# Two-layer decoder with scan, LSTM, attention and routed expert feed-forward

A Trainium2 kernel in raw Bass, and a series of changes to it. Each change is traced through the code, then its result is given.

The kernel runs a decoder over 16 sequences of 512 positions and 256 features, in units of four sequences by 128 positions. For each of six stages `planned` merges the steps of two lanes and an LSTM stream into one list, and each engine issues its own part of that list. In attention PE forms scores in PSUM, DVE masks them into `w.ex` and takes row maxima, Pool subtracts these, ACT exponentiates, and PE transposes and multiplies by the values. Semaphores with counted waits, written out by hand, order the engines, and ring slots such as `w.ex[b % 2]` and `w.mx[:, u % 4, :]` are reused under those waits.

## The inputs

The reference program's inputs, by name, type and shape:

~~~text
x: float32 [16, 512, 256]
ctx_1024: float32 [16, 64, 256]
fside_BxSxS2_0: float32 [16, 512, 64]
mask_BxSxS2_bf1: bool [16, 512, 64]
mask_BxSxS2_ik1: int32 [16, 512, 64]
L0_attn_norm_w: float32 [256]
L0_attn_A_w: float32 [256, 256]
L0_attn_A_b: float32 [256]
L0_attn_B_w: float32 [256, 256]
L0_attn_C_w: float32 [256, 256]
L0_attn_D_w: float32 [256, 256]
L0_attn_out_w: float32 [256, 256]
L0_attn_out_b: float32 [256]
L0_xattn_Wq: float32 [256, 256]
L0_xattn_bq: float32 [256]
L0_xattn_Wk: float32 [256, 256]
L0_xattn_bk: float32 [256]
L0_xattn_Wv: float32 [256, 256]
L0_xattn_bv: float32 [256]
L0_xattn_Wo: float32 [256, 256]
L0_xattn_bo: float32 [256]
L0_ffn_W: float32 [256, 256]
L0_ffn_b: float32 [256]
L0_ffn_V_r: float32 [256, 32]
L0_ffn_C: float32 [256, 32]
L1_attn_W_ih: float32 [80, 256]
L1_attn_W_hh: float32 [80, 20]
L1_attn_b_ih: float32 [80]
L1_attn_b_hh: float32 [80]
L1_attn_W_mu: float32 [3, 20]
L1_attn_b_mu: float32 [3]
L1_attn_W_sig: float32 [1, 20]
L1_attn_b_sig: float32 [1]
L1_xattn_wq_k: float32 [256, 256]
L1_xattn_wq_b: float32 [256]
L1_xattn_wk_k: float32 [256, 256]
L1_xattn_wk_b: float32 [256]
L1_xattn_wv_k: float32 [256, 256]
L1_xattn_wv_b: float32 [256]
L1_xattn_wo_k: float32 [256, 256]
L1_xattn_wo_b: float32 [256]
L1_ffn_w_router: float32 [8, 256]
L1_ffn_w_fc: float32 [8, 128, 256]
L1_ffn_w_proj: float32 [8, 256, 128]
~~~

## The kernel

This version passes the check below. Parts that the changes do not touch are left out, as marked.

~~~python
from contextlib import ExitStack
import concourse.bass as bass
from concourse import mybir
ALU = mybir.AluOpType
ACT = mybir.ActivationFunctionType
F32 = mybir.dt.float32
BF16 = mybir.dt.bfloat16
AX_X = mybir.AxisListType.X
P = 128
B, S, D = 16, 512, 256
SK, H = 64, 16
GB = 4
NC_, NG = S // P, B // GB
NT = GB * P
NH = D // P
NP = H // 2
HD = D // H
PE_ = 20
NE = 8
STEPS = P // NG
EPS = 1e-5
FMAX = 3.4028234663852886e38
VW = 2 * HD + 2
LAYER0_UNITS = (12, 4)
def bodies(stage):
    return NG // 2 if stage < 2 else NG
def lane_unit(lane, stage, r):
    if stage < 2:
        return 0, stage, 2 * r + lane, 2 * stage + r, 2 * stage + r
# ... lines 30 to 32 left out
def chunks_done(lane, c):
    return 2 * min(c + 1, 2) + (NG * max(c - 1, 0) if lane == 0 else 0)
LANES = [[lane_unit(lane, stage, r) for stage in range(NC_ + 2) if lane or stage < NC_ for r in range(bodies(stage))]
         for lane in range(2)]
class LayerNorm:
    def __init__(self, lane, sb, sem):
        name, self.first = f"ln{lane}", LAYER0_UNITS[lane]
        self.stats, self.mv = sb(f"{name}_stats", [P, GB, 6]), sb(f"{name}_mv", [P, GB, 2])
        self.ve, self.rstd = sb(f"{name}_ve", [P, 2, GB]), sb(f"{name}_rstd", [P, 2, GB])
        self.tmp = sb(f"{name}_tmp", [P, 4, GB])
        self.small, self.inv, self.normed = sem(f"{name}_small"), sem(f"{name}_inv"), sem(f"{name}_normed")
        self.turned, self.landed = sem(f"{name}_turned"), sem(f"{name}_landed")
    def before(self, layer, n, k):
        return 4 * n + k if layer == 0 else 4 * self.first + 2 * n + k - 4
    def before_small(self, layer, n, k):
        return 26 * n + (0, 11, 16, 21)[k] if layer == 0 else 26 * self.first + 10 * n + 5 * (k - 4)
    def before_roots(self, layer, n, k):
        return 5 * n + (0, 2, 3, 4)[k] if layer == 0 else 5 * self.first + 2 * n + k - 4
class Scan:
    def __init__(self, lane, sem):
        self.x_load, self.base_ready, self.p_ready = sem(f"x_load{lane}"), sem(f"base_ready{lane}"), sem(f"p_ready{lane}")
        self.t_act, self.u_ready, self.a_ready = sem(f"t_act{lane}"), sem(f"u_ready{lane}"), sem(f"a_ready{lane}")
        self.s_carry, self.c_ready, self.s_scan = sem(f"s_carry{lane}"), sem(f"c_ready{lane}"), sem(f"s_scan{lane}")
        self.g_ready, self.y_ready, self.x1_ready = sem(f"g_ready{lane}"), sem(f"y_ready{lane}"), sem(f"x1_ready{lane}")
        self.f_proj, self.f_base, self.x3_ready = sem(f"f_proj{lane}"), sem(f"f_base{lane}"), sem(f"x3_ready{lane}")
        self.xg_pe, self.xg_ready = sem(f"xg_pe{lane}"), sem(f"xg_ready{lane}")
        self.x3_store, self.xln_store = sem(f"x3_store{lane}"), sem(f"xln_store{lane}")
class Attention:
    def __init__(self, name, sem):
        self.q, self.q_ready, self.kbd = sem(f"{name}_q"), sem(f"{name}_q_ready"), sem(f"{name}_kbd")
        self.scores, self.masked, self.top = sem(f"{name}_scores"), sem(f"{name}_masked"), sem(f"{name}_top")
        self.shifted, self.exped, self.summed = sem(f"{name}_shifted"), sem(f"{name}_exped"), sem(f"{name}_summed")
        self.gated, self.turned, self.exT = sem(f"{name}_gated"), sem(f"{name}_turned"), sem(f"{name}_exT")
        self.pv, self.inv, self.o = sem(f"{name}_pv"), sem(f"{name}_inv"), sem(f"{name}_o")
        self.o_turned, self.oT, self.proj = sem(f"{name}_o_turned"), sem(f"{name}_oT"), sem(f"{name}_proj")
        self.base, self.done, self.v_load = sem(f"{name}_base"), sem(f"{name}_done"), sem(f"{name}_v_load")
        self.m_load, self.neg = sem(f"{name}_m_load"), sem(f"{name}_neg")
class Tiles:
    def __init__(self, name, sb):
        self.xres, self.xnat = sb(f"{name}_xres", [P, GB, D]), sb(f"{name}_xnat", [P, GB, D])
        self.xT, self.qT = sb(f"{name}_xT", [P, NH, NT]), sb(f"{name}_qT", [P, NH, NT])
        self.kg = sb(f"{name}_kg", [P, NH, GB, SK])
        self.kbd = [sb(f"{name}_kbd{i}", [P, NH, NE, SK]) for i in range(2)]
        self.vg = sb(f"{name}_vg", [P, GB, NP * VW])
        self.scratch = sb(f"{name}_scratch", [P, 3 * NH * GB * (P + 1)])
        self.ex = [self.scratch[:, i * H * SK:(i + 1) * H * SK].rearrange("p (a k) -> p a k", a=H) for i in range(2)]
        self.exT = self.scratch[:, 2 * H * SK:3 * H * SK].rearrange("p (j a t) -> p j a t", j=2, a=4)
        self.mx, self.sums, self.rs = sb(f"{name}_mx", [P, 4, NE]), sb(f"{name}_sums", [P, 4, NE]), sb(f"{name}_rs", [P, 4, NE])
        self.neg = sb(f"{name}_neg", [P, GB, SK])
def positive(value):
    return not (isinstance(value, int) and value <= 0)
def norm_steps(k, after, rms=False):
    steps = [("dve", "stat", 2 * k + h, 0.9, after[h:h + 1]) for h in range(2)]
    steps += [("pool", "root", k, 1.0, [("stat", 2 * k + 1)])]
    if rms:
        steps += [("dve", "rms", 0, 0.6, [("root", k)]), ("pool", "root", 9, 1.0, [("rms", 0)])]
    steps += [("dve", "norm", 2 * k + h, 0.65, [("root", 9 if rms else k)]) for h in range(2)]
    steps += [("pe", "turn", 2 * k + h, 0.45, [("norm", 2 * k + h)]) for h in range(2)]
    steps += [("act", "land", 2 * k + h, 0.5, [("turn", 2 * k + 1)]) for h in range(2)]
    return steps
def attention_steps(l, k):
    steps = [("pe", "query", h, 1.7, [("land", 2 * k + 1)]) for h in range(2)]
    steps += [("act", "qland", h, 0.6, [("query", h)]) for h in range(2)]
    steps += [("dve", "neg", 0, 0.2, [])]
    for u in range(2 * GB):
        steps += [
            ("pool", "keys", u, 1.0, [("score", u - 4)]),
            ("pe", "score", u, 0.85, [("qland", u % 2), ("keys", u), ("mask", u - 2)]),
            ("dve", "mask", u, 0.6, [("score", u), ("neg", 0), ("pturn", u - 4)]),
            ("dve", "max", u, 0.6, [("mask", u)]),
            ("pool", "shift", u, 1.0, [("max", u)]),
            ("act", "exp", u, 0.5, [("shift", u)])]
        if l == 1:
            steps += [("dve", "sums", u, 0.85, [("exp", u), ("o", u - 4)]), ("pool", "gate", u, 1.22, [("sums", u)])]
        steps += [
            ("pe", "pturn", u, 0.45, [("gate" if l else "exp", u), ("pland" if l else "o", u - 1)]),
            ("act", "pland", u, 0.5, [("pturn", u), ("pv", u - 2)]),
            ("pe", "pv", u, 0.8, [("pland", u), ("o", u - 1)]),
            ("dve", "o", u, 0.2 if l else 0.45, [("pv", u)] + ([("sums", u)] if l else []))]
    steps += [("pool", "orow", 0, 2.3, [("shift", 7)])]
    steps += [("pe", "oturn", h, 0.45, [("o", 4 * h + 3), ("mask", 7)]) for h in range(2)]
    steps += [("act", "oland", h, 0.5, [("oturn", 1)]) for h in range(2)]
    steps += [("pe", "proj", h, 1.75, [("oland", 1)]) for h in range(2)]
    steps += [("dve", "add", h, 0.65, [("proj", h), ("orow", 0)]) for h in range(2)]
    return steps
def layer0_steps():
    steps = norm_steps(0, [], rms=True)
    steps += [("dve", "base", 0, 1.4, [("rms", 0)]), ("pool", "brow", 0, 2.3, [("base", 0)]),
              ("sp", "loadx", 0, 0.1, [("base", 0), ("norm", 1)]), ("dve", "carryin", 0, 0.3, [])]
    before = [[], [], [], [("tanh", 0)], [("u", 0)], [("tanh", 1)], [("tanh", 2)], [("tanh", 3)]]
    for m in range(NH):
        for j in range(4):
            steps += [("pe", "product", 4 * m + j, 1.7, [("land", 1)] + before[4 * m + j])]
            if j != 1:
                steps += [("act", "tanh", 3 * m + max(j - 1, 0), 0.5, [("product", 4 * m + j)])]
        steps += [("dve", "u", m, 0.65, [("tanh", 3 * m), ("product", 4 * m + 1)]), ("dve", "a", m, 0.4, [("tanh", 3 * m + 1)])]
    steps += [("dve", "scan", 0, 1.15, [("a", 1), ("u", 1), ("carryin", 0)]), ("dve", "gated", 0, 1.3, [("scan", 0), ("tanh", 5)])]
    steps += [("pe", "out", h, 1.75, [("gated", 0)]) for h in range(2)]
    steps += [("dve", "x1", h, 0.65, [("out", h), ("brow", 0)]) for h in range(2)]
    steps += norm_steps(1, [("x1", 0), ("x1", 1)]) + attention_steps(0, 1)
    steps += [("sp", "loadc", 0, 0.1, [("pv", 7)])]
    steps += norm_steps(2, [("add", 0), ("add", 1)])
    steps += [("pool", "frow", 0, 2.3, [("norm", 5)])]
    steps += [("pe", "ffn", h, 1.75, [("land", 5)]) for h in range(2)]
    steps += [("dve", "x3", h, 0.65, [("ffn", h), ("frow", 0)]) for h in range(2)]
    steps += norm_steps(3, [("x3", 0), ("x3", 1)])
    steps += [("sp", "store", 0, 0.1, [("norm", 7)]),
              ("pe", "gatein", 0, 1.7, [("land", 7)]), ("act", "gatein", 1, 0.6, [("gatein", 0)])]
    return steps
def layer1_steps(c):
    steps = [("sp", "loadx3", 0, 0.1, []), ("pe", "rows", 0, 0.85, []), ("act", "rows", 1, 0.5, [("rows", 0)]),
             ("dve", "rows", 2, 3.3, [("rows", 0)]), ("dve", "rows", 3, 2.3, [("rows", 2), ("rows", 1)])]
    for i in range(c + 1):
        steps += [
            ("pe", "pos", i, 0.85, [("rows", 3), ("square", i - 1)]),
            ("act", "square", i, 0.5, [("pos", i), ("ctx", i - 2)]),
            ("act", "weight", i, 0.55, [("square", i)]),
            ("pool", "weight2", i, 1.25 if i < c else 2.6, [("weight", i)]),
            ("pe", "ctx", i, 2.6, [("weight2", i)])]
        if i >= 2:
            steps += [("sp", "history", i, 0.1, [("ctx", i - 2)])]
    steps += [("dve", "size", 0, 0.1, [("ctx", c)]), ("pool", "root", 8, 1.0, [("size", 0)])]
    steps += [("dve", "x4", h, 0.85, [("root", 8)]) for h in range(2)]
    steps += [("sp", "history", 9, 0.1, [("ctx", c)])]
    steps += norm_steps(4, [("x4", 0), ("x4", 1)]) + attention_steps(1, 4)
    steps += [("sp", "loadc", 0, 0.1, [("gate", 7), ("pv", 7)])]
    steps += norm_steps(5, [("add", 0), ("add", 1)])
    steps += [("pe", "router", 0, 2.4, [("land", 11)]), ("dve", "router", 1, 0.4, [("router", 0)]),
              ("act", "router", 2, 0.15, [("router", 1)]), ("dve", "router", 3, 0.5, [("router", 2)]),
              ("pe", "router", 4, 0.5, [("router", 3)]), ("act", "router", 5, 0.5, [("router", 4)])]
    for e in range(NE):
        steps += [
            ("pe", "hidden", e, 1.7, [("router", 5), ("kept", e - 2)]),
            ("act", "relu", e, 0.5, [("hidden", e), ("squared", e - 2)]),
            ("dve", "leaky", e, 0.65, [("relu", e)]),
            ("pe", "select", e, 0.25, [("leaky", e)]),
            ("dve", "kept", e, 0.65, [("select", e)]),
            ("act", "squared", e, 0.55, [("kept", e), ("expert", e - 2)]),
            ("pe", "expert", e, 1.75, [("squared", e)])]
    steps += [("dve", "x6", h, 0.65, [("expert", NE - 1)]) for h in range(2)]
    steps += [("sp", "store", 0, 0.1, [("x6", 1)])]
    return steps
def lstm_steps(count):
    steps = [("pool", "slots", k, 0.55, [("gates", 8 * k - 13)]) for k in range(count // 8)]
    for s in range(count):
        steps += [("pe", "gates", s, 0.15, [("state", s - 1), ("slots", s // 8)]), ("act", "tanh", s, 0.15, [("gates", s)]),
                  ("dve", "cell", s, 0.35, [("tanh", s)]), ("act", "tcell", s, 0.15, [("cell", s)]),
                  ("dve", "state", s, 0.35 if s % 8 < 7 else 0.75, [("tcell", s)])]
    return steps
HOPS = {"pe": 0.22, "act": 0.2, "dve": 0.18, "pool": 0.1, "sp": 0.2}
PACE = {0: (0.0, 4.0, 0.4), 1: (96.0, 16.0, 0.6), 2: (120.0, 0.0, 0.3), 3: (136.0, 0.0, 0.25), 4: (124.0, -22.0, 0.15),
        5: (0.0, 0.0, 0.15)}
HALVED = ("product", "query", "out", "proj", "ffn", "hidden", "expert", "gated", "base")
IDLE, FILL, WARM = 0.3, 0.9, (0, 4, 5)
def planned(stage):
    recurrence, (spread, lead, window) = P // bodies(stage), PACE[stage]
    streams = {0: layer0_steps() if stage < NC_ else [], 1: layer1_steps(stage - 2) if stage >= 2 else layer0_steps(),
               2: lstm_steps(recurrence) if 1 <= stage <= NC_ else []}
    steps, after, last = {}, {}, {}
    for stream, found in streams.items():
        for engine, family, index, takes, needs in found:
            needs = [(stream, x[0], 2 * x[1] + 1 if x[0] in HALVED else x[1]) for x in needs if x[1] >= 0]
            halves = 2 if family in HALVED else 1
            for index in range(halves * index, halves * index + halves):
                key = (stream, family, index)
                if (stream, engine, family) in last:
                    needs = needs + [last[stream, engine, family]]
                last[stream, engine, family] = key
                steps[key] = (engine, takes / halves, needs)
    for key, (_, _, needs) in steps.items():
        for x in needs:
            after.setdefault(x, []).append(key)
    rest = {}
    def remaining(key):
        if key not in rest:
            rest[key] = steps[key][1] + HOPS[steps[key][0]] + max([remaining(x) for x in after.get(key, [])], default=0.0)
        return rest[key]
    start, end, free, order = {}, {}, {}, []
    waiting = set(steps)
    while waiting:
        best = None
        for key in waiting:
            engine, takes, needs = steps[key]
            if any(x in waiting for x in needs):
                continue
            ready = max([end[x] + (HOPS[steps[x][0]] if steps[x][0] != engine else 0.1) for x in needs], default=0.0)
            rank = remaining(key) + lead * key[0]
            if key[0] == 2:
                ready = max(ready, spread * key[2] / recurrence) if key[1] == "gates" else ready
                rank += 1000.0
            begin = max(ready, free.get(engine, 0.0))
            offer = (round(begin / window), -rank, begin, key)
            if best is None or offer < best:
                best = offer
        key = best[3]
        engine, takes, _ = steps[key]
        start[key], end[key] = best[2], best[2] + takes
        free[engine] = end[key]
        waiting.remove(key)
        order.append((engine, *key))
    kept, last = [], 0.0
    for who, *key in order:
        key = tuple(key)
        if who == "pe":
            gap = start[key] - last
            if gap > IDLE and stage in WARM:
                kept += [("pe", 3, "warm", i) for i in range(int(gap * FILL / 0.22))]
            last = end[key]
        kept.append((who, *key))
    return kept
PLANS = {stage: planned(stage) for stage in range(6)}
def positions(c, g):
    return sum(range(1, c + 1)) * NG + (c + 1) * g
def run_stages(engine, name, step, lstm_step):
    def body(stage, r):
        for who, stream, family, index in PLANS[stage]:
            if who == name and stream == 2:
# ... lines 250 to 262 left out
def decoder_program(nc, a, out):
    ctx = ExitStack()
    with ctx:
        def sb(name, shape, dt=F32):
            return ctx.enter_context(nc.sbuf_tensor(name, shape, dt))
        def ps(name, shape, dt=F32):
            return ctx.enter_context(nc.psum_tensor(name, shape, dt))
        def sem(name):
            return ctx.enter_context(nc.semaphore(name))
        x3_dram = nc.dram_tensor("x3_dram", [B, S, D], F32, kind="Internal").ap()
        xln_dram = nc.dram_tensor("xln_dram", [B, S, D], F32, kind="Internal").ap()
        k_dram = nc.dram_tensor("k_dram", [2, P, NH, B, SK], F32, kind="Internal").ap()
        v_dram = nc.dram_tensor("v_dram", [2, B, P, NP * VW], F32, kind="Internal").ap()
# ... lines 276 to 307 left out
        R = sb("R", [P, B, 3 * P])
# ... lines 309 to 339 left out
        KT = [tiles[l].scratch[:, 0:NH * B * SK].rearrange("p (h b k) -> p h b k", h=NH, b=B) for l in range(2)]
# ... lines 341 to 367 left out
        NLOAD = 0
# ... lines 369 to 399 left out
        NLOAD = 16 * (len(loads) + len(late_loads))
# ... lines 401 to 490 left out
        def _(pe):
# ... lines 492 to 531 left out
            def attention_step(l, layer, family, i_, n, m):
                t, w = at[l], tiles[l]
                if family == "query":
                    half, k = divmod(i_, 2)
                    if i_ == 0:
                        pe.wait_ge(ln[l].landed, 2 * ln[l].before(layer, n, (1, 4)[layer]) + 2)
                    i = pe.matmul(banks[l][2 - half], wQ[layer][:, k, half * P:(half + 1) * P], w.xT[:, k, :],
                                  start=(k == 0), stop=(k == NH - 1))
                    if k:
                        i.then_inc(t.q, 1)
                    return
                if family == "oturn":
                    pe.wait_ge(t.o, 2 * GB * m + GB * i_ + GB)
                    if i_ == 0:
                        pe.wait_ge(t.masked, 2 * GB * m + 2 * GB)
                    turn(l, i_, w.xnat, t.o_turned)
                    return
                if family == "proj":
                    pe.wait_ge(t.oT, 2 * m + 2)
                    project(l, i_, w.xT, wO[layer], t.proj)
                    return
                u, (b, j), N = i_, divmod(i_, 2), 2 * GB * m + i_
                if family == "score":
                    if u < 2:
                        pe.wait_ge(t.q_ready, 2 * m + u + 1)
                    else:
                        pe.wait_ge(t.masked, N - 1)
                    pe.wait_ge(t.kbd, N + 1)
                    pe.matmul(banks[l][j], w.qT[:, j, b * P:(b + 1) * P],
                              w.kbd[b % 2][:, j, :, :].rearrange("p a k -> p (a k)"), start=True, stop=True
                              ).then_inc(t.scores, 1)
                elif family == "pturn":
                    if layer == 0:
                        pe.wait_ge(t.exped, N + 1)
                    else:
                        pe.wait_ge(t.gated, 2 * GB * n + i_ + 1)
                    if u and l == 0:
                        pe.wait_ge(t.o, N)
                    elif u:
                        pe.wait_ge(t.exT, N)
                    for p in range(4):
                        src = w.ex[b % 2][:, 8 * j + 2 * p:8 * j + 2 * p + 2, :].rearrange("p a k -> p (a k)")
                        i = pe.transpose(t_bank[l][:, p * P:(p + 1) * P], src, ident[:, :])
                    i.then_inc(t.turned, 1)
                elif family == "pv":
                    if u == 0:
                        pe.wait_ge(t.v_load, 16 * m + 16)
                    elif l == 1:
                        pe.wait_ge(t.o, N)
                    pe.wait_ge(t.exT, N + 1)
                    for p in range(4):
                        q = 4 * j + p
                        i = pe.matmul(o_bank[l][:, q * VW:(q + 1) * VW], w.exT[:, j, p, :], w.vg[:, b, q * VW:(q + 1) * VW],
                                      start=True, stop=True)
                    i.then_inc(t.pv, 1)
            def pe_lstm(family, s, c, time, k, pieces):
                if s % 8 == 0:
                    pe.wait_ge(l_in, pieces + s // 8 + 1)
                pe.wait_ge(l_t, k + s + 1)
                pe.matmul(pg[0:B, 0:80], slots[:, s % STEPS, :], wcat[:, :], start=True, stop=True).then_inc(l_pe, 1)
            def pe_step(lane, layer, family, i_, c, g, n, m):
                l0 = scans[lane]
                if family in ("query", "score", "pturn", "pv", "oturn", "proj"):
                    attention_step(lane, layer, family, i_, n, m)
                elif family == "warm":
                    pe.matmul(pg[:, :] if layer == 0 else banks[0][0], warm[:, 0:P], warm[:, :], start=True, stop=True)
                elif family == "turn":
                    k, h = divmod(i_, 2)
                    pe.wait_ge(ln[lane].normed, 2 * ln[lane].before(layer, n, k) + h + 1)
                    turn(lane, h, tiles[lane].xnat, ln[lane].turned)
                elif family == "product":
                    i_, k = divmod(i_, 2)
                    half, j = divmod(i_, 4)
                    if k:
                        pass
# ... lines 607 to 612 left out
                    elif i_ >= 3:
                        pe.wait_ge(l0.t_act, 6 * n + max(i_ - 3, 1))
                    w = (wD, wB, wA, wC)[j]
                    bank = banks[lane][(0, 1, 2, 0, 1, 2, 0, 1)[i_]]
# ... lines 617 to 624 left out
                    pe.wait_ge(ln[lane].landed, 2 * ln[lane].before(0, n, 2) + 2)
                    project(lane, i_, tiles[lane].xT, wF, l0.f_proj)
                elif family == "gatein":
                    pe.wait_ge(ln[lane].landed, 2 * ln[lane].before(0, n, 3) + 2)
                    for k in range(NH):
                        i = pe.matmul(banks[lane][2][0:96, :], wih[:, k, :], tiles[lane].xT[:, k, :], start=(k == 0), stop=(k == NH - 1))
                    i.then_inc(l0.xg_pe, 1)
                elif family == "rows":
                    pe.wait_ge(l_out, 4 * NG * (c + 1))
                    pe.matmul(qc, wms[:, :], R[:, bass.ds(GB * g, GB), (c % 3) * P:(c % 3 + 1) * P],
                              start=True, stop=True).then_inc(z_pe, 1)
                elif family == "pos":
                    if i_ == 0:
                        pe.wait_ge(u_rows, 2 * n + 2)
                    else:
                        pe.wait_ge(pos_sq, positions(c, g) + i_)
                    pe.matmul(qb, posl[:, i_, :], urow[:, :], start=True, stop=True).then_inc(pos_pe, 1)
                elif family == "ctx":
                    pe.wait_ge(pos_w2, positions(c, g) + i_ + 1)
                    even, odd = c // 2 + 1, (c + 1) // 2
                    loaded = [sum(k // 2 + 1 for k in range(c)) * NG + even * g,
                              sum((k + 1) // 2 for k in range(c)) * NG + odd * g][i_ % 2] + i_ // 2 + 1
                    pe.wait_ge(xln_load[i_ % 2], 16 * loaded)
                    for b in range(GB):
                        pe.matmul(pairs[1][:, b * D:(b + 1) * D], wT[i_ % 2][:, b * P:(b + 1) * P], xln[:, i_ % 2, b, :],
                                  start=(i_ == 0 and b % 2 == 0), stop=(i_ == c), skip_group_check=True)
                    for b in range(GB):
                        i = pe.matmul(qc[:, b:b + 1], wsq[i_ % 2][:, b * P:(b + 1) * P], ones[:, :],
# ... lines 653 to 676 left out
                elif family == "select":
                    pe.wait_ge(fc_sum, NE * n + i_ + 1)
                    pe.matmul(banks[1][2 + i_ % 2], sel[:, i_, :], ohT[:, :], start=True, stop=True).then_inc(sel_pe, 1)
                elif family == "expert":
                    i_, half = divmod(i_, 2)
# ... lines 682 to 690 left out
        def _(act):
            act.wait_ge(w_load, NLOAD)
            n = 0
            for l in range(2):
                for m in range(NH):
                    for j in range(2):
                        act.wait_ge(prep_pe, n + 1)
                        act.activation(KT[l][:, m, 8 * j:8 * j + 8, :].rearrange("p b k -> p (b k)"),
                                       banks[1][n % 2], ACT.Identity,
                                       bias=biasK[l][:, m:m + 1]).then_inc(prep_ev, 1)
                        n += 1
            act.wait_ge(prep_done, 1)
            def act_lstm(family, s, c, time, k, pieces):
                if family == "tanh":
                    act.wait_ge(l_pe, k + s + 1)
                    act.activation(gates[:, 0:80], pg[0:B, 0:80], ACT.Tanh).then_inc(l_tanh, 1)
                else:
                    act.wait_ge(l_c, k + s + 1)
                    act.activation(tcell[:, :], gates[:, 80:100], ACT.Tanh, scale=0.5).then_inc(l_tc, 1)
            def act_step(lane, layer, family, i_, c, g, n, m):
                t, w, l0 = at[lane], tiles[lane], scans[lane]
                if family == "land":
                    k, h = divmod(i_, 2)
                    if h == 0:
                        act.wait_ge(ln[lane].turned, 2 * ln[lane].before(layer, n, k) + 2)
                    act.activation(w.xT[:, h, :], banks[lane][h], ACT.Identity).then_inc(ln[lane].landed, 1)
                elif family == "oland":
                    if i_ == 0:
                        act.wait_ge(t.o_turned, 2 * m + 2)
                    act.activation(w.xT[:, i_, :], banks[lane][i_], ACT.Identity).then_inc(t.oT, 1)
                elif family == "qland":
                    act.wait_ge(t.q, 2 * m + i_ + 1)
                    act.activation(w.qT[:, i_, :], banks[lane][2 - i_], ACT.Identity,
                                   bias=biasQ[layer][:, i_:i_ + 1], scale=0.25).then_inc(t.q_ready, 1)
                elif family == "exp":
                    b, j = divmod(i_, 2)
                    act.wait_ge(t.shifted, 2 * GB * m + i_ + 1)
                    ex = w.ex[b % 2][:, NE * j:NE * j + NE, :]
                    act.activation(ex, ex, ACT.Exp).then_inc(t.exped, 1)
                elif family == "pland":
                    act.wait_ge(t.turned, 2 * GB * m + i_ + 1)
                    if i_ >= 2:
                        act.wait_ge(t.pv, 2 * GB * m + i_ - 1)
                    act.activation(w.exT[:, i_ % 2, :, :], t_bank[lane].rearrange("p (a t) -> p a t", a=4),
                                   ACT.Identity).then_inc(t.exT, 1)
                elif family == "tanh":
                    half, j = divmod(i_, 3)
                    bank = banks[lane][(0, 2, 0, 1, 0, 1)[i_]]
                    act.wait_ge(l0.p_ready, 8 * n + 4 * half + (1, 3, 4)[j])
                    if j == 0:
                        act.activation(tD[lane], bank, ACT.Tanh, scale=0.5).then_inc(l0.t_act, 1)
                    elif j == 1:
                        act.activation(sA[lane][:, GB * half:GB * half + GB, 1:P + 1], bank.rearrange("p (b t) -> p b t", b=GB),
                                       ACT.Tanh, bias=biasA[:, half:half + 1], scale=0.5).then_inc(l0.t_act, 1)
                    else:
                        act.activation(w.qT[:, half, :], bank, ACT.Tanh, scale=0.5).then_inc(l0.t_act, 1)
                elif family == "gatein":
                    act.wait_ge(l0.xg_pe, n + 1)
                    if c == 3:
                        act.wait_ge(z_pe, NG)
                    act.activation(R[0:96, bass.ds(GB * g, GB), (c % 3) * P:(c % 3 + 1) * P],
                                   banks[lane][2][0:96, :].rearrange("p (b t) -> p b t", b=GB), ACT.Identity,
                                   bias=biasG[:, 0:1]).then_inc(l0.xg_ready, 1)
                elif family == "rows":
                    act.wait_ge(z_pe, n + 1)
                    act.activation(zrow[:, 0, :], qc[96:97, :], ACT.Exp, scale=-1.0).then_inc(z_exp, 1)
                elif family == "square":
                    act.wait_ge(pos_pe, positions(c, g) + i_ + 1)
# ... lines 759 to 761 left out
                elif family == "weight":
                    act.wait_ge(pos_sq, positions(c, g) + i_ + 1)
                    act.activation(wT[i_ % 2][:, :], wT[i_ % 2][:, :], ACT.Exp, scale=-1.0).then_inc(pos_w, 1)
                elif family == "router" and i_ == 2:
                    act.wait_ge(r_small, 4 * n + 2)
                    act.activation(lg[:, 1, :, :], lg[:, 0, :, :], ACT.Exp).then_inc(r_exp, 1)
                elif family == "router":
                    act.wait_ge(oh_pe, n + 1)
                    act.activation(ohT[:, :], qb[0:NE, :], ACT.Identity).then_inc(oh_ev, 1)
                elif family == "relu":
                    act.wait_ge(fc_pe, NE * n + i_ + 1)
                    if i_ >= 2:
                        act.wait_ge(fc_sq, NE * n + i_ - 1)
                    act.activation(hr[i_ % 2][:, :], banks[1][2 + i_ % 2], ACT.Relu).then_inc(fc_relu, 1)
                elif family == "squared":
                    act.wait_ge(fc_mask, NE * n + i_ + 1)
# ... lines 778 to 782 left out
        def _(dve):
# ... lines 784 to 818 left out
            dve.tensor_tensor(wF[:, :, :], banks[0][0][:, 0:NH * D].rearrange("p (h n) -> p h n", h=NH), wF[:, :, :],
                              ALU.add).then_inc(wf_ev, 1)
            for l in range(2):
                for b in range(B):
# ... lines 823 to 828 left out
                    for e in range(2):
                        r = slice(64 * e, 64 * e + 64)
                        dve.tensor_tensor(
                            vb[r, :, e * HD:(e + 1) * HD],
                            bank[r, 0:D].rearrange("p (q e w) -> p q e w", e=2, w=HD)[:, :, e, :],
                            once[r, l, :].rearrange("p (q e w) -> p q e w", e=2, w=HD)[:, :, e, :],
                            ALU.add).then_inc(prep_v, 1)
            dve.wait_ge(prep_ev, 8)
            dve.wait_ge(k_store, 32)
# ... lines 838 to 841 left out
            def statistics(s, h, small, src):
# ... lines 843 to 850 left out
                if h:
                    dve.wait_ge(s.small, small + 4)
                    dve.tensor_scalar(s.ve[:, 0, :], s.mv[:, :, 1], EPS, None, ALU.add).then_inc(s.small, 1)
            def rms(s, small, roots):
                dve.wait_ge(s.inv, roots + 1)
# ... lines 856 to 858 left out
                dve.wait_ge(s.small, small + 7)
                dve.tensor_scalar(s.ve[:, 1, :], s.tmp[:, 1, :], EPS, None, ALU.add).then_inc(s.small, 1)
                dve.tensor_tensor(s.tmp[:, 2, :], s.mv[:, :, 0], s.rstd[:, 0, :], ALU.mult).then_inc(s.small, 1)
                dve.tensor_scalar(s.tmp[:, 0, :], s.rstd[:, 0, :], 1.0, None, ALU.add).then_inc(s.small, 1)
            def normalise(s, h, scale, src, dst):
                for b in (2 * h, 2 * h + 1):
                    i = dve.tensor_scalar(dst[:, b, :], src[:, b, :], s.mv[:, b, 0:1], scale[:, b:b + 1],
                                          ALU.subtract, ALU.mult)
                i.then_inc(s.normed, 1)
            def add_product(l, h, done):
                x = tiles[l].xres[:, 2 * h:2 * h + 2, :]
                dve.tensor_tensor(x, banks[l][h].rearrange("p (b d) -> p b d", b=2), x, ALU.add).then_inc(done, 1)
            def attention_step(l, layer, family, i_, n, m):
                t, w = at[l], tiles[l]
                u, (b, j), N = i_, divmod(i_, 2), 2 * GB * m + i_
                heads = slice(NE * j, NE * j + NE)
                if family == "neg":
                    if layer == 0:
                        dve.wait_ge(t.m_load, 32 * n + 32)
                        dve.tensor_scalar(w.neg[:, :, :], mask8[l][:, :, :], 1.0, FMAX, ALU.subtract, ALU.mult).then_inc(t.neg, 1)
                    else:
                        dve.wait_ge(t.m_load, 32 * LAYER0_UNITS[l] + 48 * n + 48)
                        dve.tensor_scalar(w.neg[:, :, :], mask32[:, :, :], 1.0, 1e9, ALU.subtract, ALU.mult).then_inc(t.neg, 1)
                elif family == "mask":
                    if u == 0:
                        dve.wait_ge(t.neg, m + 1)
                    if u >= 4:
                        dve.wait_ge(t.turned, N - 3)
                    dve.wait_ge(t.scores, N + 1)
                    dve.tensor_tensor(w.ex[b % 2][:, heads, :], banks[l][j].rearrange("p (a k) -> p a k", a=NE),
                                      w.neg[:, b:b + 1, :].broadcast_to([P, NE, SK]), ALU.add).then_inc(t.masked, 1)
                elif family == "max":
                    dve.wait_ge(t.masked, N + 1)
                    dve.tensor_reduce(w.mx[:, u % 4, :], w.ex[b % 2][:, heads, :], AX_X, ALU.max).then_inc(t.top, 1)
                elif family == "sums":
                    dve.wait_ge(t.exped, N + 1)
                    dve.tensor_reduce(w.sums[:, u % 4, :], w.ex[b % 2][:, heads, :], AX_X, ALU.add).then_inc(t.summed, 1)
                    dve.wait_ge(t.summed, 2 * GB * n + i_ + 1)
                    dve.reciprocal(w.rs[:, u % 4, :], w.sums[:, u % 4, :]).then_inc(t.inv, 1)
                elif family == "o":
                    o = o_bank[l][:, 4 * j * VW:4 * (j + 1) * VW].rearrange("p (q w) -> p q w", w=VW)
                    rs = w.rs[:, u % 4, :].rearrange("p (q e) -> p q e", e=2)
                    dve.wait_ge(t.pv, N + 1)
                    if layer == 0:
                        dve.reciprocal(rs, o[:, :, 2 * HD:VW]).then_inc(t.inv, 1)
                    dve.wait_ge(t.inv, N + 1)
                    dve.tensor_tensor(
                        w.xnat[:, b, j * P:(j + 1) * P].rearrange("p (q e w) -> p q e w", e=2, w=HD),
                        o[:, :, 0:2 * HD].rearrange("p q (e w) -> p q e w", e=2),
                        w.rs[:, u % 4, :].rearrange("p (q e o) -> p q e o", e=2, o=1).broadcast_to([P, 4, 2, HD]),
                        ALU.mult).then_inc(t.o, 1)
                elif family == "add":
                    dve.wait_ge(t.proj, 2 * m + i_ + 1)
                    if i_ == 0:
                        dve.wait_ge(t.base, m + 1)
                    add_product(l, i_, t.done)
            def dve_step(lane, layer, family, i_, c, g, n, m):
# ... lines 916 to 963 left out
                elif family == "u":
                    dve.wait_ge(l0.p_ready, 8 * n + 4 * i_ + 2)
                    dve.wait_ge(l0.t_act, 6 * n + 3 * i_ + 1)
                    dve.scalar_tensor_tensor(
                        sU[lane][:, GB * i_:GB * i_ + GB, 1:P + 1], tD[lane].rearrange("p (b t) -> p b t", b=GB), 1.0,
                        banks[lane][1 + i_].rearrange("p (b t) -> p b t", b=GB), ALU.add, ALU.mult).then_inc(l0.u_ready, 1)
                elif family == "a":
                    decay = sA[lane][:, GB * i_:GB * i_ + GB, 1:P + 1]
                    dve.wait_ge(l0.t_act, 6 * n + 3 * i_ + 2)
                    dve.tensor_scalar(decay, decay, 0.5, 0.5, ALU.mult, ALU.add).then_inc(l0.a_ready, 1)
                elif family == "scan":
                    dve.wait_ge(l0.a_ready, 2 * n + 2)
                    dve.wait_ge(l0.u_ready, 2 * n + 2)
                    dve.wait_ge(l0.s_carry, n + 1)
                    flat = lambda v: v.rearrange("p a t -> p (a t)")
                    dve.tensor_tensor_scan(flat(sH[lane]), flat(sA[lane]), flat(sU[lane]), 0.0, ALU.mult, ALU.add).then_inc(l0.c_ready, 1)
                elif family == "gated":
                    if i_ == 0:
# ... lines 982 to 1045 left out
            def position_rows(part, c, g, n):
                m3 = lambda j: mrow[:, j, :].rearrange("p (b t) -> p b t", b=GB)
                z3 = lambda j: zrow[:, j, :].rearrange("p (b t) -> p b t", b=GB)
                J = jrow[:, 0:1, c * P:(c + 1) * P].broadcast_to([1, GB, P])
                RJ = jrow[:, 1:2, c * P:(c + 1) * P].broadcast_to([1, GB, P])
                if part == 2:
# ... lines 1052 to 1059 left out
                    dve.wait_ge(z_small, 5 * n + 2)
                    dve.tensor_tensor(m3(1)[:, :, 1:P + 1], z3(1), z3(2), ALU.add).then_inc(z_small, 1)
                    return
                dve.wait_ge(z_small, 5 * n + 3)
                dve.tensor_tensor_scan(mrow[:, 2, :], mrow[:, 0, :], mrow[:, 1, :], 0.0, ALU.mult, ALU.add).then_inc(z_small, 1)
                dve.wait_ge(z_exp, n + 1)
                dve.tensor_scalar(zrow[:, 0, :], zrow[:, 0, :], 1.0, 0.5 ** 0.5, ALU.add, ALU.mult).then_inc(z_small, 1)
                dve.wait_ge(z_small, 5 * n + 4)
                dve.tensor_scalar(mcarry[:, bass.ds(GB * g, GB)].rearrange("p (b o) -> p b o", o=1), m3(2)[:, :, P:P + 1],
# ... lines 1069 to 1073 left out
            def dve_lstm(family, s, c, time, k, pieces):
                k = k + s
                if family == "cell":
                    dve.wait_ge(l_tanh, k + 1)
                    dve.scalar_tensor_tensor(uprod[:, :], gates[:, 0:40], 1.0, gates[:, 60:100], ALU.add, ALU.mult).then_inc(l_u, 1)
                    dve.wait_ge(l_u, k + 1)
                    dve.scalar_tensor_tensor(gates[:, 80:100], uprod[:, 20:40], 0.5, uprod[:, 0:20], ALU.mult,
                                             ALU.add).then_inc(l_c, 1)
                    return
                dve.wait_ge(l_tc, k + 1)
# ... lines 1084 to 1095 left out
        def _(pool):
            pool.wait_ge(prep_done, 1)
            def add_row(l, row, done):
                w = tiles[l]
                pool.tensor_tensor(w.xres[:, :, :], w.xres[:, :, :],
                                   row[:, :].rearrange("p (o d) -> p o d", o=1).broadcast_to([P, GB, D]),
                                   ALU.add).then_inc(done, 1)
            def pool_lstm(family, i_, c, time, k, pieces):
                if i_ == 0:
# ... lines 1105 to 1112 left out
            def pool_step(lane, layer, family, i_, c, g, n, m):
                t, w, l0, s = at[lane], tiles[lane], scans[lane], ln[lane]
                b, j = divmod(i_, 2)
                N = 2 * GB * m + i_
                if family == "root":
                    if i_ == 8:
                        pool.wait_ge(n_a, n + 1)
                        pool.tensor_tensor(nrm[:, 1, :], nrm[:, 0, :], neghalf[:, :], ALU.pow).then_inc(n_b, 1)
                    elif i_ == 9:
# ... lines 1122 to 1134 left out
                elif family == "keys":
                    if i_ == 0:
                        pool.wait_ge(t.m_load, 32 * n + 32 if layer == 0 else 32 * LAYER0_UNITS[lane] + 48 * n + 48)
                    if positive(N - 3):
                        pool.wait_ge(t.scores, N - 3)
                    pool.tensor_tensor(
                        w.kbd[b % 2][:, j, :, :], w.kg[:, j, b:b + 1, :].broadcast_to([P, NE, SK]),
                        headmask[:, :].rearrange("p (a o) -> p a o", o=1).broadcast_to([P, NE, SK]), ALU.mult
                    ).then_inc(t.kbd, 1)
                elif family == "shift":
                    ex = w.ex[b % 2][:, NE * j:NE * j + NE, :]
                    pool.wait_ge(t.top, N + 1)
                    pool.tensor_tensor(ex, ex, w.mx[:, i_ % 4, :].rearrange("p (a o) -> p a o", o=1).broadcast_to([P, NE, SK]),
                                       ALU.subtract).then_inc(t.shifted, 1)
                elif family == "gate":
                    ex = w.ex[b % 2][:, NE * j:NE * j + NE, :]
                    pool.wait_ge(t.summed, 2 * GB * n + i_ + 1)
                    pool.tensor_tensor(ex, ex, gp[:, b:b + 1, :].broadcast_to([P, NE, SK]), ALU.mult).then_inc(t.gated, 1)
                elif family == "weight2":
                    k = positions(c, g) + i_
                    wt, sq = wT[i_ % 2], wsq[i_ % 2]
                    pool.wait_ge(pos_w, k + 1)
                    if i_ == c:
# ... lines 1158 to 1163 left out
def _constants():
# ... lines 1165 to 1175 left out
    return {
        "c_ident": np.eye(P, dtype=np.float32), "c_tri": (p[:, None] <= p[None, :]).astype(np.float32),
        "c_headmask": (p[:, None] // HD == np.arange(NE)[None, :]).astype(np.float32),
        "c_rank": np.tile(np.arange(NE, 0, -1, dtype=np.float32), (P, 1)),
# ... lines 1180 to 1182 left out
def kernel(**inputs):
# ... lines 1184 to 1215 left out
    for name, v in data.items():
        v = _np.ascontiguousarray(v)
        arrays[f"in_{name}"] = v
        args[name] = nc.dram_tensor(f"in_{name}", v.shape, _mybir.dt.from_np(v.dtype), kind="ExternalInput").ap()
    out = nc.dram_tensor("out_0", (B, S, D), F32, kind="ExternalOutput").ap()
# ... lines 1221 to 1224 left out
~~~

## The check

Each version is built for the chip and then run in the instruction-level simulator with its race detector on. The run must end, and the outputs must be finite and agree with the reference within bounds. A version can fail by a data race (a PSUM bank conflict among them), a semaphore race, a deadlock, NaN or inf, wrong values, a read of memory that it has not written, or a refusal by the build. The simulator fills memory that was never written with NaN and refuses most reads of bytes that still belong to an earlier tile.

## Change 1, to the kernel above

~~~diff
--- before.py
+++ after.py
@@ -180,10 +180,10 @@
                   ("dve", "state", s, 0.35 if s % 8 < 7 else 0.75, [("tcell", s)])]
     return steps
 HOPS = {"pe": 0.22, "act": 0.2, "dve": 0.18, "pool": 0.1, "sp": 0.2}
-PACE = {0: (0.0, 4.0, 0.4), 1: (96.0, 16.0, 0.6), 2: (120.0, 0.0, 0.3), 3: (136.0, 0.0, 0.25), 4: (124.0, -22.0, 0.15),
-        5: (0.0, 0.0, 0.15)}
+PACE = {0: (0.0, 0.0, 0.3), 1: (124.0, 0.0, 0.3), 2: (120.0, 0.0, 0.3), 3: (125.0, 0.0, 0.3), 4: (125.0, 0.0, 0.3),
+        5: (125.0, 0.0, 0.3)}
 HALVED = ("product", "query", "out", "proj", "ffn", "hidden", "expert", "gated", "base")
-IDLE, FILL, WARM = 0.3, 0.9, (0, 4, 5)
+IDLE, FILL, WARM = 0.3, 0.9, (0, 1, 2, 3, 4, 5)
 def planned(stage):
     recurrence, (spread, lead, window) = P // bodies(stage), PACE[stage]
     streams = {0: layer0_steps() if stage < NC_ else [], 1: layer1_steps(stage - 2) if stage >= 2 else layer0_steps(),
@@ -594,7 +594,10 @@
                 if family in ("query", "score", "pturn", "pv", "oturn", "proj"):
                     attention_step(lane, layer, family, i_, n, m)
                 elif family == "warm":
-                    pe.matmul(pg[:, :] if layer == 0 else banks[0][0], warm[:, 0:P], warm[:, :], start=True, stop=True)
+                    if layer in (1, 2, 3):
+                        pe.matmul(pg[64:128, 0:256], ident[:, 0:64], wA[:, 0, :], start=True, stop=True)
+                    else:
+                        pe.matmul(pg[:, :] if layer == 0 else banks[0][0], warm[:, 0:P], warm[:, :], start=True, stop=True)
                 elif family == "turn":
                     k, h = divmod(i_, 2)
                     pe.wait_ge(ln[lane].normed, 2 * ln[lane].before(layer, n, k) + h + 1)
@@ -875,10 +878,10 @@
                 if family == "neg":
                     if layer == 0:
                         dve.wait_ge(t.m_load, 32 * n + 32)
-                        dve.tensor_scalar(w.neg[:, :, :], mask8[l][:, :, :], 1.0, FMAX, ALU.subtract, ALU.mult).then_inc(t.neg, 1)
+                        dve.tensor_scalar(w.neg[:, :, :], mask8[l][:, :, :], 1.0, -FMAX, ALU.subtract, ALU.mult).then_inc(t.neg, 1)
                     else:
                         dve.wait_ge(t.m_load, 32 * LAYER0_UNITS[l] + 48 * n + 48)
-                        dve.tensor_scalar(w.neg[:, :, :], mask32[:, :, :], 1.0, 1e9, ALU.subtract, ALU.mult).then_inc(t.neg, 1)
+                        dve.tensor_scalar(w.neg[:, :, :], mask32[:, :, :], 1.0, -1e9, ALU.subtract, ALU.mult).then_inc(t.neg, 1)
                 elif family == "mask":
                     if u == 0:
                         dve.wait_ge(t.neg, m + 1)
~~~

The change retunes PACE, lets every stage take warm matmuls, with a new target pg[64:128, 0:256] for stages 1 to 3, and negates the factor that builds w.neg. Two things are to be checked: whether the new warm matmul leaves intact the pg[0:B, 0:80] that act_lstm reads, and whether the sign of w.neg suits the ALU.add in "mask" and the ALU.max in "max".

`ident[:, 0:64]` has 64 stationary columns, so the new warm matmul writes partitions 64 to 127 and 256 fp32 columns, 1,024 bytes of the bank. `act_lstm` reads `pg[0:B, 0:80]`, partitions 0 to 15. The Trainium skill's PSUM page keys both collisions and the clearing of written bits to bank and 32-partition quadrant. Quadrants 2 and 3 are written and quadrant 0 is read, so the gates stay intact.

`1.0, -FMAX, ALU.subtract, ALU.mult` computes (mask - 1) times -FMAX: 0 where the mask is 1, and +FMAX where it is 0. "mask" still uses `ALU.add`, and a score vanishes in rounding beside FMAX, so an excluded key holds +FMAX. "max" then takes FMAX for its row.

"shift" leaves 0 at excluded keys and about -FMAX at admitted ones, and "exp" turns these into 1 and 0. In layer 1, +1e9 does the same. Such rows average the values of exactly the keys that the mask excludes: finite, but wrong.

Verdict: it gives wrong values.

Result: the version gave wrong values.

~~~text
output 0 (16, 512, 256): relative error 7.835e-02 (under 2e-2 is asked for); farthest at (3, 158, 46): -0.48654794692993164 for -9.771480560302734
~~~

## Change 2, to the kernel above

~~~diff
--- before.py
+++ after.py
@@ -90,7 +90,7 @@
     steps += [("pe", "turn", 2 * k + h, 0.45, [("norm", 2 * k + h)]) for h in range(2)]
     steps += [("act", "land", 2 * k + h, 0.5, [("turn", 2 * k + 1)]) for h in range(2)]
     return steps
-def attention_steps(l, k):
+def attention_steps(l, k, ahead=False):
     steps = [("pe", "query", h, 1.7, [("land", 2 * k + 1)]) for h in range(2)]
     steps += [("act", "qland", h, 0.6, [("query", h)]) for h in range(2)]
     steps += [("dve", "neg", 0, 0.2, [])]
@@ -100,8 +100,7 @@
             ("pe", "score", u, 0.85, [("qland", u % 2), ("keys", u), ("mask", u - 2)]),
             ("dve", "mask", u, 0.6, [("score", u), ("neg", 0), ("pturn", u - 4)]),
             ("dve", "max", u, 0.6, [("mask", u)]),
-            ("pool", "shift", u, 1.0, [("max", u)]),
-            ("act", "exp", u, 0.5, [("shift", u)])]
+            ("act", "exp", u, 1.05, [("max", u)])]
         if l == 1:
             steps += [("dve", "sums", u, 0.85, [("exp", u), ("o", u - 4)]), ("pool", "gate", u, 1.22, [("sums", u)])]
         steps += [
@@ -109,7 +108,7 @@
             ("act", "pland", u, 0.5, [("pturn", u), ("pv", u - 2)]),
             ("pe", "pv", u, 0.8, [("pland", u), ("o", u - 1)]),
             ("dve", "o", u, 0.2 if l else 0.45, [("pv", u)] + ([("sums", u)] if l else []))]
-    steps += [("pool", "orow", 0, 2.3, [("shift", 7)])]
+    steps += [("pool", "orow", 0, 2.3, [("keys", 7)])]
     steps += [("pe", "oturn", h, 0.45, [("o", 4 * h + 3), ("mask", 7)]) for h in range(2)]
     steps += [("act", "oland", h, 0.5, [("oturn", 1)]) for h in range(2)]
     steps += [("pe", "proj", h, 1.75, [("oland", 1)]) for h in range(2)]
@@ -172,6 +171,7 @@
     steps += [("dve", "x6", h, 0.65, [("expert", NE - 1)]) for h in range(2)]
     steps += [("sp", "store", 0, 0.1, [("x6", 1)])]
     return steps
+FAVOUR = {}
 def lstm_steps(count):
     steps = [("pool", "slots", k, 0.55, [("gates", 8 * k - 13)]) for k in range(count // 8)]
     for s in range(count):
@@ -180,8 +180,8 @@
                   ("dve", "state", s, 0.35 if s % 8 < 7 else 0.75, [("tcell", s)])]
     return steps
 HOPS = {"pe": 0.22, "act": 0.2, "dve": 0.18, "pool": 0.1, "sp": 0.2}
-PACE = {0: (0.0, 4.0, 0.4), 1: (96.0, 16.0, 0.6), 2: (120.0, 0.0, 0.3), 3: (136.0, 0.0, 0.25), 4: (124.0, -22.0, 0.15),
-        5: (0.0, 0.0, 0.15)}
+PACE = {0: (0.0, 0.0, 0.3), 1: (124.0, 0.0, 0.3), 2: (120.0, 0.0, 0.3), 3: (125.0, 0.0, 0.3), 4: (125.0, 0.0, 0.3),
+        5: (125.0, 0.0, 0.3)}
 HALVED = ("product", "query", "out", "proj", "ffn", "hidden", "expert", "gated", "base")
 IDLE, FILL, WARM = 0.3, 0.9, (0, 4, 5)
 def planned(stage):
@@ -216,7 +216,7 @@
             if any(x in waiting for x in needs):
                 continue
             ready = max([end[x] + (HOPS[steps[x][0]] if steps[x][0] != engine else 0.1) for x in needs], default=0.0)
-            rank = remaining(key) + lead * key[0]
+            rank = remaining(key) + lead * key[0] + FAVOUR.get((stage, key[0], key[1]), 0)
             if key[0] == 2:
                 ready = max(ready, spread * key[2] / recurrence) if key[1] == "gates" else ready
                 rank += 1000.0
@@ -724,9 +724,11 @@
                                    bias=biasQ[layer][:, i_:i_ + 1], scale=0.25).then_inc(t.q_ready, 1)
                 elif family == "exp":
                     b, j = divmod(i_, 2)
-                    act.wait_ge(t.shifted, 2 * GB * m + i_ + 1)
-                    ex = w.ex[b % 2][:, NE * j:NE * j + NE, :]
-                    act.activation(ex, ex, ACT.Exp).then_inc(t.exped, 1)
+                    act.wait_ge(t.top, 2 * GB * m + i_ + 1)
+                    for h in range(NE):
+                        ex = w.ex[b % 2][:, NE * j + h, :]
+                        i = act.activation(ex, ex, ACT.Exp, bias=w.mx[:, i_ % 4, h:h + 1], scale=-1.0)
+                    i.then_inc(t.exped, 1)
                 elif family == "pland":
                     act.wait_ge(t.turned, 2 * GB * m + i_ + 1)
                     if i_ >= 2:
@@ -875,21 +877,21 @@
                 if family == "neg":
                     if layer == 0:
                         dve.wait_ge(t.m_load, 32 * n + 32)
-                        dve.tensor_scalar(w.neg[:, :, :], mask8[l][:, :, :], 1.0, FMAX, ALU.subtract, ALU.mult).then_inc(t.neg, 1)
+                        dve.tensor_scalar(w.neg[:, :, :], mask8[l][:, :, :], 1.0, -FMAX, ALU.subtract, ALU.mult).then_inc(t.neg, 1)
                     else:
                         dve.wait_ge(t.m_load, 32 * LAYER0_UNITS[l] + 48 * n + 48)
-                        dve.tensor_scalar(w.neg[:, :, :], mask32[:, :, :], 1.0, 1e9, ALU.subtract, ALU.mult).then_inc(t.neg, 1)
+                        dve.tensor_scalar(w.neg[:, :, :], mask32[:, :, :], 1.0, -1e9, ALU.subtract, ALU.mult).then_inc(t.neg, 1)
                 elif family == "mask":
                     if u == 0:
                         dve.wait_ge(t.neg, m + 1)
                     if u >= 4:
                         dve.wait_ge(t.turned, N - 3)
                     dve.wait_ge(t.scores, N + 1)
-                    dve.tensor_tensor(w.ex[b % 2][:, heads, :], banks[l][j].rearrange("p (a k) -> p a k", a=NE),
-                                      w.neg[:, b:b + 1, :].broadcast_to([P, NE, SK]), ALU.add).then_inc(t.masked, 1)
+                    dve.tensor_tensor(w.ex[b % 2][:, heads, :], w.neg[:, b:b + 1, :].broadcast_to([P, NE, SK]),
+                                      banks[l][j].rearrange("p (a k) -> p a k", a=NE), ALU.subtract).then_inc(t.masked, 1)
                 elif family == "max":
                     dve.wait_ge(t.masked, N + 1)
-                    dve.tensor_reduce(w.mx[:, u % 4, :], w.ex[b % 2][:, heads, :], AX_X, ALU.max).then_inc(t.top, 1)
+                    dve.tensor_reduce(w.mx[:, u % 4, :], w.ex[b % 2][:, heads, :], AX_X, ALU.min).then_inc(t.top, 1)
                 elif family == "sums":
                     dve.wait_ge(t.exped, N + 1)
                     dve.tensor_reduce(w.sums[:, u % 4, :], w.ex[b % 2][:, heads, :], AX_X, ALU.add).then_inc(t.summed, 1)
@@ -1141,11 +1143,6 @@
                         w.kbd[b % 2][:, j, :, :], w.kg[:, j, b:b + 1, :].broadcast_to([P, NE, SK]),
                         headmask[:, :].rearrange("p (a o) -> p a o", o=1).broadcast_to([P, NE, SK]), ALU.mult
                     ).then_inc(t.kbd, 1)
-                elif family == "shift":
-                    ex = w.ex[b % 2][:, NE * j:NE * j + NE, :]
-                    pool.wait_ge(t.top, N + 1)
-                    pool.tensor_tensor(ex, ex, w.mx[:, i_ % 4, :].rearrange("p (a o) -> p a o", o=1).broadcast_to([P, NE, SK]),
-                                       ALU.subtract).then_inc(t.shifted, 1)
                 elif family == "gate":
                     ex = w.ex[b % 2][:, NE * j:NE * j + NE, :]
                     pool.wait_ge(t.summed, 2 * GB * n + i_ + 1)
~~~

The change drops Pool's "shift" step, stores negated masked scores, takes their minimum, lets eight activations per u subtract and exponentiate, and retunes PACE. Two things are to be checked: whether w.neg, ALU.subtract, ALU.min and the activation's scale and bias together give the exponential of score minus maximum, and whether each w.mx slot stays unchanged until all eight activations have read it.

(mask - 1) times -FMAX is 0 for an admitted key and +FMAX for an excluded one. "mask" stores `w.neg` minus the score: -score, or FMAX after rounding. `ALU.min` therefore yields minus the largest admitted score. With `scale=-1.0` and that minimum as bias, the activation takes score minus maximum for admitted keys and about -FMAX for excluded ones, which gives 0. A fully excluded row has -FMAX + FMAX = 0, still finite. In layer 1, 1e9 plays the same part.

"max" of u writes slot `u % 4`, which u + 4 rewrites. "mask" of u + 4 first waits for `t.turned` to count the transposes of u. Those wait for `t.exped` in layer 0, or in layer 1 for `t.gated`, which follows "sums" and so `t.exped`. The increment sits on the eighth activation of ScalarE's FIFO queue. For the next m, DVE's FIFO queue has already passed "o" of u = 7, whose `t.pv` wait lies behind the same chain. Every bias is read before its slot is rewritten.

Verdict: it passes the check.

Result: the version passed the check.

## Change 3, to the kernel above

~~~diff
--- before.py
+++ after.py
@@ -180,10 +180,10 @@
                   ("dve", "state", s, 0.35 if s % 8 < 7 else 0.75, [("tcell", s)])]
     return steps
 HOPS = {"pe": 0.22, "act": 0.2, "dve": 0.18, "pool": 0.1, "sp": 0.2}
-PACE = {0: (0.0, 4.0, 0.4), 1: (96.0, 16.0, 0.6), 2: (120.0, 0.0, 0.3), 3: (136.0, 0.0, 0.25), 4: (124.0, -22.0, 0.15),
-        5: (0.0, 0.0, 0.15)}
+PACE = {0: (0.0, 0.0, 0.3), 1: (124.0, 0.0, 0.3), 2: (120.0, 0.0, 0.3), 3: (125.0, 0.0, 0.3), 4: (125.0, 0.0, 0.3),
+        5: (125.0, 0.0, 0.3)}
 HALVED = ("product", "query", "out", "proj", "ffn", "hidden", "expert", "gated", "base")
-IDLE, FILL, WARM = 0.3, 0.9, (0, 4, 5)
+IDLE, FILL, WARM = 0.3, 0.9, (0, 1, 2, 3, 4, 5)
 def planned(stage):
     recurrence, (spread, lead, window) = P // bodies(stage), PACE[stage]
     streams = {0: layer0_steps() if stage < NC_ else [], 1: layer1_steps(stage - 2) if stage >= 2 else layer0_steps(),
@@ -594,7 +594,10 @@
                 if family in ("query", "score", "pturn", "pv", "oturn", "proj"):
                     attention_step(lane, layer, family, i_, n, m)
                 elif family == "warm":
-                    pe.matmul(pg[:, :] if layer == 0 else banks[0][0], warm[:, 0:P], warm[:, :], start=True, stop=True)
+                    if layer in (1, 2, 3):
+                        pe.matmul(pg[64:128, 0:256], ident[:, 0:64], wA[:, 0, :], start=True, stop=True)
+                    else:
+                        pe.matmul(pg[:, :] if layer == 0 else banks[0][0], warm[:, 0:P], warm[:, :], start=True, stop=True)
                 elif family == "turn":
                     k, h = divmod(i_, 2)
                     pe.wait_ge(ln[lane].normed, 2 * ln[lane].before(layer, n, k) + h + 1)
~~~

The change retunes PACE, lets every stage take warm matmuls, and sends those of stages 1 to 3 to pg[64:128, 0:256]. Two things are to be checked: whether that matmul stays clear of the bank quadrant and written bits of pg[0:B, 0:80] used by pe_lstm and act_lstm, and whether the reordered PLANS keep every wait reachable and every shared buffer guarded.

`ident[:, 0:64]` gives 64 output partitions, so the matmul writes partitions 64 to 127, quadrants 2 and 3, in 256 fp32 columns. `pe_lstm` writes and `act_lstm` reads partitions 0 to 15, quadrant 0. The Trainium skill's PSUM page says that different quadrants of one bank run together cleanly, and that a first matmul clears written bits only in the quadrants it writes. `pe_lstm` also sets `start=True`. Stage 0, which uses all of `pg`, has no LSTM steps, because these need `1 <= stage <= NC_`.

`planned` skips any step for which `any(x in waiting for x in needs)` holds, and each engine's list is a subsequence of that one order. PACE only chooses among steps whose needs are already placed, so no step is queued ahead of one in its needs. The wait of "ctx" on `xln_load` lies outside its needs, but SP's "history" for i needs only "ctx" i - 2, and `offer` sorts by begin first, so it is placed before "ctx" i, which must also follow the 2.6 of "ctx" i - 1. Within a unit the reused slots of scores, keys and `w.ex` are guarded by counts: "score" waits for `t.masked` at N - 1 before reusing its bank, "keys" for `t.scores` at N - 3, "mask" for `t.turned` at N - 3. A warm matmul neither waits nor increments, so every count stands.

Verdict: it passes the check.

Result: the version passed the check.

## Change 4, on top of change 2

~~~diff
--- before.py
+++ after.py
@@ -61,7 +61,7 @@
     def __init__(self, name, sem):
         self.q, self.q_ready, self.kbd = sem(f"{name}_q"), sem(f"{name}_q_ready"), sem(f"{name}_kbd")
         self.scores, self.masked, self.top = sem(f"{name}_scores"), sem(f"{name}_masked"), sem(f"{name}_top")
-        self.shifted, self.exped, self.summed = sem(f"{name}_shifted"), sem(f"{name}_exped"), sem(f"{name}_summed")
+        self.exped, self.summed = sem(f"{name}_exped"), sem(f"{name}_summed")
         self.gated, self.turned, self.exT = sem(f"{name}_gated"), sem(f"{name}_turned"), sem(f"{name}_exT")
         self.pv, self.inv, self.o = sem(f"{name}_pv"), sem(f"{name}_inv"), sem(f"{name}_o")
         self.o_turned, self.oT, self.proj = sem(f"{name}_o_turned"), sem(f"{name}_oT"), sem(f"{name}_proj")
@@ -90,7 +90,7 @@
     steps += [("pe", "turn", 2 * k + h, 0.45, [("norm", 2 * k + h)]) for h in range(2)]
     steps += [("act", "land", 2 * k + h, 0.5, [("turn", 2 * k + 1)]) for h in range(2)]
     return steps
-def attention_steps(l, k, ahead=False):
+def attention_steps(l, k):
     steps = [("pe", "query", h, 1.7, [("land", 2 * k + 1)]) for h in range(2)]
     steps += [("act", "qland", h, 0.6, [("query", h)]) for h in range(2)]
     steps += [("dve", "neg", 0, 0.2, [])]
@@ -887,11 +887,11 @@
                     if u >= 4:
                         dve.wait_ge(t.turned, N - 3)
                     dve.wait_ge(t.scores, N + 1)
-                    dve.tensor_tensor(w.ex[b % 2][:, heads, :], w.neg[:, b:b + 1, :].broadcast_to([P, NE, SK]),
-                                      banks[l][j].rearrange("p (a k) -> p a k", a=NE), ALU.subtract).then_inc(t.masked, 1)
+                    dve.tensor_tensor(w.ex[b % 2][:, heads, :], banks[l][j].rearrange("p (a k) -> p a k", a=NE),
+                                      w.neg[:, b:b + 1, :].broadcast_to([P, NE, SK]), ALU.add).then_inc(t.masked, 1)
                 elif family == "max":
                     dve.wait_ge(t.masked, N + 1)
-                    dve.tensor_reduce(w.mx[:, u % 4, :], w.ex[b % 2][:, heads, :], AX_X, ALU.min).then_inc(t.top, 1)
+                    dve.tensor_reduce(w.mx[:, u % 4, :], w.ex[b % 2][:, heads, :], AX_X, ALU.max).then_inc(t.top, 1)
                 elif family == "sums":
                     dve.wait_ge(t.exped, N + 1)
                     dve.tensor_reduce(w.sums[:, u % 4, :], w.ex[b % 2][:, heads, :], AX_X, ALU.add).then_inc(t.summed, 1)
@@ -1143,6 +1143,11 @@
                         w.kbd[b % 2][:, j, :, :], w.kg[:, j, b:b + 1, :].broadcast_to([P, NE, SK]),
                         headmask[:, :].rearrange("p (a o) -> p a o", o=1).broadcast_to([P, NE, SK]), ALU.mult
                     ).then_inc(t.kbd, 1)
+                elif family == "shift":
+                    ex = w.ex[b % 2][:, NE * j:NE * j + NE, :]
+                    pool.wait_ge(t.top, N + 1)
+                    pool.tensor_tensor(ex, ex, w.mx[:, i_ % 4, :].rearrange("p (a o) -> p a o", o=1).broadcast_to([P, NE, SK]),
+                                       ALU.subtract).then_inc(t.shifted, 1)
                 elif family == "gate":
                     ex = w.ex[b % 2][:, NE * j:NE * j + NE, :]
                     pool.wait_ge(t.summed, 2 * GB * n + i_ + 1)
~~~

The change removes the shifted semaphore and the unused ahead parameter, returns "mask" to ALU.add and "max" to ALU.max, and puts a "shift" branch back into pool_step. Two things are to be checked: whether no entry of PLANS reaches the branch that names t.shifted, and whether w.neg and the scale and bias of "exp" match the sign of what "mask" and "max" now store.

`PLANS` takes its attention steps from `attention_steps`, which in the version it starts from lists "keys", "gate" and "orow" for Pool and no "shift". The name `t.shifted` is evaluated only if that branch is entered, and "exp" waits on `t.top`. The missing semaphore is never asked for, so this place does no harm.

`w.neg` is still built with -FMAX: 0 for an admitted key, +FMAX for an excluded one. "mask" now adds it, so `w.ex` holds the score or +FMAX, and `ALU.max` returns FMAX for any row with an excluded key. The activation keeps `scale=-1.0` and the bias `w.mx[:, i_ % 4, h:h + 1]`. An excluded key gets -FMAX + FMAX = 0, but an admitted key gets FMAX minus its score, and the exponential overflows to Inf in `w.ex`, a view of `scratch`. With 1e9 in layer 1 it overflows too.

A row without excluded keys would get maximum minus score, reversed weights. Those can stay finite and would then show only in the output; the Inf appears as the activation writes.

Verdict: it produces NaN or inf.

Result: the version produced NaN or inf.

~~~text
NonfiniteError: dt.float32@l1_scratch_set:[[3096, 128], [1, 64]]_acted has 6656 nonfinite elements, 81.25%
~~~

## Change 5, on top of change 3

~~~diff
--- before.py
+++ after.py
@@ -888,11 +888,11 @@
                     if u >= 4:
                         dve.wait_ge(t.turned, N - 3)
                     dve.wait_ge(t.scores, N + 1)
-                    dve.tensor_tensor(w.ex[b % 2][:, heads, :], banks[l][j].rearrange("p (a k) -> p a k", a=NE),
-                                      w.neg[:, b:b + 1, :].broadcast_to([P, NE, SK]), ALU.add).then_inc(t.masked, 1)
+                    dve.tensor_tensor(w.ex[b % 2][:, heads, :], w.neg[:, b:b + 1, :].broadcast_to([P, NE, SK]),
+                                      banks[l][j].rearrange("p (a k) -> p a k", a=NE), ALU.subtract).then_inc(t.masked, 1)
                 elif family == "max":
                     dve.wait_ge(t.masked, N + 1)
-                    dve.tensor_reduce(w.mx[:, u % 4, :], w.ex[b % 2][:, heads, :], AX_X, ALU.max).then_inc(t.top, 1)
+                    dve.tensor_reduce(w.mx[:, u % 4, :], w.ex[b % 2][:, heads, :], AX_X, ALU.min).then_inc(t.top, 1)
                 elif family == "sums":
                     dve.wait_ge(t.exped, N + 1)
                     dve.tensor_reduce(w.sums[:, u % 4, :], w.ex[b % 2][:, heads, :], AX_X, ALU.add).then_inc(t.summed, 1)
@@ -1144,11 +1144,6 @@
                         w.kbd[b % 2][:, j, :, :], w.kg[:, j, b:b + 1, :].broadcast_to([P, NE, SK]),
                         headmask[:, :].rearrange("p (a o) -> p a o", o=1).broadcast_to([P, NE, SK]), ALU.mult
                     ).then_inc(t.kbd, 1)
-                elif family == "shift":
-                    ex = w.ex[b % 2][:, NE * j:NE * j + NE, :]
-                    pool.wait_ge(t.top, N + 1)
-                    pool.tensor_tensor(ex, ex, w.mx[:, i_ % 4, :].rearrange("p (a o) -> p a o", o=1).broadcast_to([P, NE, SK]),
-                                       ALU.subtract).then_inc(t.shifted, 1)
                 elif family == "gate":
                     ex = w.ex[b % 2][:, NE * j:NE * j + NE, :]
                     pool.wait_ge(t.summed, 2 * GB * n + i_ + 1)
~~~

The change makes "mask" store w.neg minus the scores, makes "max" take a minimum, and deletes the "shift" branch from pool_step. Two things are to be checked: whether the sign of w.neg and the activation in "exp" fit the negated scores and their minimum, and whether t.shifted still receives the increments for which "exp" waits.

`w.neg` is (mask - 1) times FMAX: 0 or -FMAX. Subtracting scores from it stores -score for admitted keys and about -FMAX for excluded ones. "exp" is `act.activation(ex, ex, ACT.Exp)`, without scale or bias, so admitted keys would be weighted by exp(-score), the reverse of the softmax. That is a fault, but a wait stands ahead of the activation.

`attention_steps` still lists eight "shift" steps per unit. The deleted branch gave one `.then_inc(t.shifted, 1)` for each, matching the wait in "exp" for `2 * GB * m + i_ + 1`. With it gone `t.shifted` stays at 0, and the first "exp" asks for 1.

ScalarE's queue is FIFO, so ACT stops there and `t.exped` stays at 0. On PE, "pturn" of u = 0 in layer 0 needs `t.exped` at 1. Matmuls start in program order, so scores queued behind it never start, and DVE's "mask" parks on `t.scores` at N + 1. ACT waits for Pool, PE for ACT and DVE for PE, while Pool's increment no longer exists.

Verdict: it deadlocks.

Result: the version deadlocked.

~~~text
DeadlockException: Deadlock detected!
simulate(): machine quiescent with 49 timeline(s) still parked — deadlock:
  core 0 I-10621: parked on SemWait { wait: SyncWait { sync_type: semaphore, id: 113, ant_name: Some("at0_scores"), wait_mode: sem_ge_imm, wait_value: Some(2), wait_reg: None }, receive_overhead_ns: 7 }
  core 0 I-10623: parked on DeviceAcquire { device: Engine { engine: DVE, component: WAIT_STAGE }, role: OTHER, parts: DeviceParts { mask: 65535, mode: 0 } }
  core 0 I-10625: parked on DeviceAcquire { device: Engine { engine: DVE, component: WAIT_STAGE }, role: OTHER, parts: DeviceParts { mask: 65535, mode: 0 } }
  core 0 I-10627: parked on DeviceAcquire { device: Engine { engine: DVE, component: WAIT_STAGE }, role: OTHER, parts: DeviceParts { mask: 65535, mode: 0 } }
[cut]
~~~
